# Raw Bass kernel for layernorm, linear-attention retrieval and an int8 dense layer: folded weights, split float32r matmuls, hand-written semaphores on five engines

A Trainium2 kernel in raw Bass, reviewed for correctness before it was run.

## The reference

~~~python
import numpy as np
import jax
import jax.numpy as jnp
def _softmax(x, axis=-1):
    return jax.nn.softmax(x, axis=axis)
def _gelu(x):
    return jax.nn.gelu(x, approximate=True)
def _silu(x):
    return jax.nn.silu(x)
def _sigmoid(x):
    return jax.nn.sigmoid(x)
def _layernorm(x, axis=-1, eps=1e-05):
    m = jnp.mean(x, axis=axis, keepdims=True)
    v = jnp.var(x, axis=axis, keepdims=True)
    return (x - m) / jnp.sqrt(v + eps)
def _scatter_add(tgt, idx, src, axis=0):
    return tgt.at[idx].add(src)
def _segment_sum(src, seg, n):
    return jax.ops.segment_sum(src, seg, n)
kernel_name = 'mk_prb_d1_jaxref_r8_0ee447'
def setup_inputs(seed: int=0):
    np.random.seed(seed)
    _w = jnp.asarray
    def _L0_attn_setup():
        import jax, jax.numpy as jnp
        import numpy as np
        B, S, HID = (2, 512, 512)
        H, HKV, D = (32, 8, 128)
        G = H // HKV
        EPS = 1e-06
        def _reference_tuple_inner(hidden_states, Wq, bq, Wk, bk, Wv, bv, Wo, M, z):
            b, s, _ = hidden_states.shape
            q = (hidden_states @ Wq.T + bq).reshape(b, s, H, D)
            k = (hidden_states @ Wk.T + bk).reshape(b, s, HKV, D)
            v = (hidden_states @ Wv.T + bv).reshape(b, s, HKV, D)
            sig_q = jax.nn.elu(q) + 1.0
            sig_k = jax.nn.elu(k) + 1.0
            q_sel = sig_q[:, :, ::G, :]
            num = jnp.einsum('bshd,hde->bshe', q_sel, M)
            den = jnp.einsum('bshd,hd->bsh', q_sel, z)[..., None] + EPS
            retrieved = num / den
            out_heads = jnp.repeat(retrieved, G, axis=2)
            output = out_heads.reshape(b, s, H * D) @ Wo.T
            M_new = M + jnp.einsum('bshd,bshe->hde', sig_k, v)
            z_new = z + sig_k.sum(axis=(0, 1))
            return (output, M_new, z_new)
        key = jax.random.key(seed)
        ks = jax.random.split(key, 10)
        s = 0.02
        return {'hidden_states': jax.random.normal(ks[0], (B, S, HID), jnp.float32), 'Wq': jax.random.normal(ks[1], (H * D, HID), jnp.float32) * s, 'bq': jnp.zeros((H * D,), jnp.float32), 'Wk': jax.random.normal(ks[2], (HKV * D, HID), jnp.float32) * s, 'bk': jnp.zeros((HKV * D,), jnp.float32), 'Wv': jax.random.normal(ks[3], (HKV * D, HID), jnp.float32) * s, 'bv': jnp.zeros((HKV * D,), jnp.float32), 'Wo': jax.random.normal(ks[4], (HID, H * D), jnp.float32) * s, 'M': jax.random.normal(ks[5], (HKV, D, D), jnp.float32), 'z': jax.random.uniform(ks[6], (HKV, D), jnp.float32) * 100.0 + 1.0}
    _L0_attn_in = _L0_attn_setup()
    def _L0_ffn_setup():
        import jax, jax.numpy as jnp
        import numpy as np
        B, S, D_IN, D_OUT = (4, 256, 512, 512)
        key = jax.random.key(seed)
        k1, k2, k3, k4 = jax.random.split(key, 4)
        inputs = jax.random.normal(k1, (B, S, D_IN), dtype=jnp.float32)
        w = jax.random.randint(k2, (D_IN, D_OUT), -128, 127, dtype=jnp.int8)
        w_scale = jax.random.uniform(k3, (D_IN, D_OUT), dtype=jnp.float32, minval=0.001, maxval=0.02)
        b = jax.random.normal(k4, (D_OUT,), dtype=jnp.float32)
        return {'inputs': inputs, 'w': w, 'w_scale': w_scale, 'b': b}
    _L0_ffn_in = _L0_ffn_setup()
    _d = {'L0_attn_hidden_states': _L0_attn_in['hidden_states'], 'L0_attn_Wq': _L0_attn_in['Wq'], 'L0_attn_bq': _L0_attn_in['bq'], 'L0_attn_Wk': _L0_attn_in['Wk'], 'L0_attn_bk': _L0_attn_in['bk'], 'L0_attn_Wv': _L0_attn_in['Wv'], 'L0_attn_bv': _L0_attn_in['bv'], 'L0_attn_Wo': _L0_attn_in['Wo'], 'L0_attn_M': _L0_attn_in['M'], 'L0_attn_z': _L0_attn_in['z'], 'L0_ffn_w': _L0_ffn_in['w'], 'L0_ffn_w_scale': _L0_ffn_in['w_scale'], 'L0_ffn_b': _L0_ffn_in['b']}
    _x0 = _d['L0_attn_hidden_states']
    _d['L0_attn_hidden_states'] = jax.random.normal(jax.random.fold_in(jax.random.key(seed), 1), (8, 256, 512), dtype=_x0.dtype)
    del _x0
    return _d
def reference(L0_attn_hidden_states, L0_attn_Wq, L0_attn_bq, L0_attn_Wk, L0_attn_bk, L0_attn_Wv, L0_attn_bv, L0_attn_Wo, L0_attn_M, L0_attn_z, L0_ffn_w, L0_ffn_w_scale, L0_ffn_b):
    def _L0_attn_ref(hidden_states, Wq, bq, Wk, bk, Wv, bv, Wo, M, z):
        import jax, jax.numpy as jnp
        import numpy as np
        B, S, HID = (2, 512, 512)
        H, HKV, D = (32, 8, 128)
        G = H // HKV
        EPS = 1e-06
        def _reference_tuple_inner(hidden_states, Wq, bq, Wk, bk, Wv, bv, Wo, M, z):
            b, s, _ = hidden_states.shape
            q = (hidden_states @ Wq.T + bq).reshape(b, s, H, D)
            k = (hidden_states @ Wk.T + bk).reshape(b, s, HKV, D)
            v = (hidden_states @ Wv.T + bv).reshape(b, s, HKV, D)
            sig_q = jax.nn.elu(q) + 1.0
            sig_k = jax.nn.elu(k) + 1.0
            q_sel = sig_q[:, :, ::G, :]
            num = jnp.einsum('bshd,hde->bshe', q_sel, M)
            den = jnp.einsum('bshd,hd->bsh', q_sel, z)[..., None] + EPS
            retrieved = num / den
            out_heads = jnp.repeat(retrieved, G, axis=2)
            output = out_heads.reshape(b, s, H * D) @ Wo.T
            M_new = M + jnp.einsum('bshd,bshe->hde', sig_k, v)
            z_new = z + sig_k.sum(axis=(0, 1))
            return (output, M_new, z_new)
        return _reference_tuple_inner(hidden_states, Wq, bq, Wk, bk, Wv, bv, Wo, M, z)[0]
    def _L0_ffn_ref(inputs, w, w_scale, b):
        import jax, jax.numpy as jnp
        import numpy as np
        B, S, D_IN, D_OUT = (4, 256, 512, 512)
        w_deq = w.astype(jnp.float32) * w_scale
        out = jnp.einsum('bsd,df->bsf', inputs, w_deq)
        return out + b
    x = L0_attn_hidden_states
    xn = _layernorm(x, axis=-1)
    x = x + _L0_attn_ref(xn, L0_attn_Wq, L0_attn_bq, L0_attn_Wk, L0_attn_bk, L0_attn_Wv, L0_attn_bv, L0_attn_Wo, L0_attn_M, L0_attn_z) + _L0_ffn_ref(xn, L0_ffn_w, L0_ffn_w_scale, L0_ffn_b)
    return x
_drawn_inputs = setup_inputs
def setup_inputs(seed=0):
    import zlib
    import numpy as np
    out = dict(_drawn_inputs(seed))
    spreads = {'L0_attn_bq': (0.0, 2.0), 'L0_attn_bk': (0.0, 0.1), 'L0_attn_bv': (0.0, 0.1)}
    factors = {'L0_attn_Wq': 200.0, 'L0_attn_Wo': 200.0, 'L0_attn_M': 200.0, 'L0_attn_z': 200.0}
    for name, (base, spread) in spreads.items():
        noise = np.random.default_rng([zlib.crc32(name.encode()), seed]).standard_normal(out[name].shape)
        drawn = base * np.exp(spread * noise) if base else spread * noise
        out[name] = jnp.asarray(drawn.astype(out[name].dtype))
    for name, factor in factors.items():
        out[name] = (out[name] * factor).astype(out[name].dtype)
    return out
~~~

## The kernel

A first version; none has passed the check yet.

The kernel keeps only the query heads that the output uses and folds `M` and the four repeated `Wo` heads of each group into one matrix `P`, so attention becomes one product of the normalised feature map with `P`. Every large product runs as three float32r passes over high and low parts to stay close to fp32. Weight preparation is staged in the not yet loaded part of `x` and interleaved with the first four tiles. Five `Fori` trips of two tiles follow, with attention two tiles behind the query step and all ordering done by explicit semaphores.

~~~python
from contextlib import ExitStack
import concourse.bass as bass
from concourse import mybir
F32 = mybir.dt.float32
F32R = mybir.dt.float32r
I8 = mybir.dt.int8
ALU = mybir.AluOpType
ACT = mybir.ActivationFunctionType
AX = mybir.AxisListType
LN_EPS = 1e-5
DEN_EPS = 1e-6
def retrieval_and_dense(nc, x_d, Wq_d, bq_d, Wo_d, M_d, z_d, w_d, wscale_d, b_d, out_d):
    P = 128
    HID = x_d.shape[-1]
    G, D, _ = M_d.shape
    R = Wq_d.shape[0] // (G * D)
    K = HID // P
    E = G * D
    HALF = E // 2
    GH = G // 2
    NC = HID // P
    xr = x_d.rearrange("b s c -> (b s) c")
    T = xr.shape[0] // P
    AHEAD = 4
    LAG = 2
    SLOTS = 5
    PAIRS = (T - 2 - AHEAD) // 2
    EARLY = T - 2 * SLOTS
    assert P == D and HID == 512 and HALF == 512 and R == 4 and T == 16 and AHEAD < EARLY
    x_t = xr.rearrange("(t p) c -> t p c", p=P)
    out_t = out_d.rearrange("b s c -> (b s) c").rearrange("(t p) c -> t p c", p=P)
    wq_t = Wq_d.rearrange("(g r p) c -> p g r c", r=R, p=P)
    bq_g = bq_d.rearrange("(g r d) -> g r d", r=R, d=D)[:, 0, :]
    with ExitStack() as ctx:
        def sb(name, shape, dt=F32):
            return ctx.enter_context(nc.sbuf_tensor(name, shape, dt))
        def bank(name):
            return ctx.enter_context(nc.psum_tensor(name, [P, 512], F32))
        def sem(name):
            return ctx.enter_context(nc.semaphore(name))
        x = sb("x", [P, T, HID])
        xn = sb("xn", [P, HID])
        xT_hi = sb("xT_hi", [P, 2, K, P], F32R)
        xT_lo = sb("xT_lo", [P, 2, K, P], F32R)
        WqT_hi = sb("WqT_hi", [P, K, E], F32R)
        WqT_lo = sb("WqT_lo", [P, K, E], F32R)
        wd_hi = sb("wd_hi", [P, K, HID], F32R)
        wd_lo = sb("wd_lo", [P, K, HID], F32R)
        P_hi = sb("P_hi", [P, G, HID], F32R)
        P_lo = sb("P_lo", [P, G, HID], F32R)
        bq_b = sb("bq_b", [P, G, D])
        z_b = sb("z_b", [P, G, D])
        b_b = sb("b_b", [P, HID])
        tbuf = sb("tbuf", [P, 2, E])
        ebuf = sb("ebuf", [P, 2, E])
        a = sb("a", [P, 4, E])
        aT_hi = sb("aT_hi", [P, 2, G, P], F32R)
        aT_lo = sb("aT_lo", [P, 2, G, P], F32R)
        Wo_sum = sb("Wo_sum", [P, 2, G, D])
        WoT = sb("WoT", [P, 2, G, P])
        MT = sb("MT", [P, G, D])
        w_i8 = sb("w_i8", [P, K, HID], I8)
        ident = sb("ident", [P, P])
        neg_half = sb("neg_half", [P, 1])
        stats = sb("stats", [P, 6])
        meanvar = sb("meanvar", [P, 2, 2])
        vareps = sb("vareps", [P, 2, 1])
        rstd = sb("rstd", [P, 2, 1])
        den = sb("den", [P, G])
        den_e = sb("den_e", [P, G])
        rden = sb("rden", [P, G])
        def stage(slot):
            return x[:, EARLY + 2 * slot:EARLY + 2 * slot + 2, :].rearrange("p t c -> p (t c)")
        wscale = a[:, 0:2, :].rearrange("p s (k n) -> p (s k) n", n=HID)
        M_sb = a[:, 3, :].rearrange("p (g e) -> p g e", g=G)
        def a_slot(t, parity):
            return 2 + parity if isinstance(t, int) and t < LAG else parity
        xT_ps = bank("xT_ps")
        q_ps = [bank("q0_ps"), bank("q1_ps")]
        dense_ps = bank("dense_ps")
        aT_ps = [bank("aT0_ps"), bank("aT1_ps")]
        spare_ps = bank("spare_ps")
        attn_ps = bank("attn_ps")
        setup_ps = [aT_ps[0], aT_ps[1], spare_ps, attn_ps]
        x_in = [sem(f"x_in{t}") for t in range(EARLY)]
        x_rest_in = sem("x_rest_in")
        stage_in = [sem(f"stage_in{s}") for s in range(SLOTS)]
        w_in, wscale_in, bq_in, z_in, b_in, M_in = (
            sem(n) for n in ("w_in", "wscale_in", "bq_in", "z_in", "b_in", "M_in"))
        consts_set = sem("consts_set")
        stats_set = sem("stats_set")
        meanvar_ready = sem("meanvar_ready")
        vareps_ready = sem("vareps_ready")
        rstd_ready = sem("rstd_ready")
        xn_ready = sem("xn_ready")
        xT_filled = sem("xT_filled")
        xT_hi_ready = sem("xT_hi_ready")
        xT_lo_ready = sem("xT_lo_ready")
        setup_filled = sem("setup_filled")
        setup_copied = sem("setup_copied")
        setup_lo_ready = sem("setup_lo_ready")
        wd_ready = sem("wd_ready")
        wd_hi_ready = sem("wd_hi_ready")
        wd_lo_ready = sem("wd_lo_ready")
        pool_pairs = sem("pool_pairs")
        pool_summed = sem("pool_summed")
        dve_pairs = sem("dve_pairs")
        dve_summed = sem("dve_summed")
        q_filled = sem("q_filled")
        q_biased = sem("q_biased")
        qneg_ready = sem("qneg_ready")
        exp_ready = sem("exp_ready")
        s_ready = sem("s_ready")
        sz_ready = sem("sz_ready")
        den_ready = sem("den_ready")
        den_e_ready = sem("den_e_ready")
        rden_ready = sem("rden_ready")
        a_ready = sem("a_ready")
        xb_ready = sem("xb_ready")
        dense_filled = sem("dense_filled")
        dense_added = sem("dense_added")
        aT_filled = sem("aT_filled")
        aT_hi_ready = sem("aT_hi_ready")
        aT_lo_ready = sem("aT_lo_ready")
        attn_filled = sem("attn_filled")
        attn_added = sem("attn_added")
        stored = sem("stored")
        block = ctx.enter_context(nc.Block())
        WQ_USES = 2 * K
        M_USE = WQ_USES
        def wo_use(c):
            return M_USE + 2 + 4 * c
        USES = wo_use(NC)
        def lo_uses_before(u):
            return sum(1 for v in range(u) if v < WQ_USES or (v >= wo_use(0) and (v - wo_use(0)) % 4 >= 2))
        def has_lo(u):
            return lo_uses_before(u + 1) > lo_uses_before(u)
        def from_tile(t, n):
            return t >= n if isinstance(t, int) else True
        def tile(t):
            return x[:, bass.ds(t, 1), :].rearrange("p a c -> p (a c)")
        def wait_x(eng, t, parity):
            if isinstance(t, int) and t < EARLY:
                eng.wait_ge(x_in[t], 16)
            else:
                eng.wait_ge(x_rest_in, 8 * (t - parity) - 8 * EARLY + 16)
        @block.sync
        def _(sp):
            def load_x(t):
                sp.dma_start(x[:, t, :], x_t[t]).then_inc(x_in[t], 16)
            def load_wq(i):
                sp.dma_start(stage(i).rearrange("p (g c) -> p g c", g=2),
                             wq_t[:, 2 * i:2 * i + 2, 0, :]).then_inc(stage_in[i], 16)
            def load_wo(k):
                n = k + 4
                c, q = k // 4, k % 4
                if n - SLOTS >= 4:
                    old = n - SLOTS - 4
                    sp.wait_ge(pool_summed if old % 2 == 0 else dve_summed, old // 2 + 1)
                elif n >= SLOTS:
                    sp.wait_ge(setup_filled, ((n - SLOTS) // 2 + 1) * K)
                sp.dma_start(stage(n % SLOTS),
                             Wo_d[c * P:(c + 1) * P, q * 2 * R * D:(q + 1) * 2 * R * D]
                             ).then_inc(stage_in[n % SLOTS], 16)
            load_x(0)
            for i in range(4):
                load_wq(i)
            load_x(1)
            sp.dma_start(w_i8[:], w_d.rearrange("(k p) n -> p k n", p=P)).then_inc(w_in, 16)
            sp.dma_start(wscale, wscale_d.rearrange("(k p) n -> p k n", p=P)).then_inc(wscale_in, 16)
            sp.dma_start(bq_b[:], bq_g.unsqueeze(0).to_broadcast([P, G, D])).then_inc(bq_in, 16)
            load_x(2)
            sp.dma_start(z_b[:], z_d.unsqueeze(0).to_broadcast([P, G, D])).then_inc(z_in, 16)
            sp.dma_start(M_sb, M_d.rearrange("g d e -> d g e")).then_inc(M_in, 16)
            sp.dma_start(b_b[:], b_d.unsqueeze(0).to_broadcast([P, HID])).then_inc(b_in, 16)
            load_x(3)
            for k in range(4 * NC):
                load_wo(k)
                if k == 5:
                    load_x(4)
                if k == 9:
                    load_x(5)
            for s in range(SLOTS):
                last = 4 * NC - SLOTS + s
                slot = (last + 4) % SLOTS
                assert slot == s
                sp.wait_ge(pool_summed if last % 2 == 0 else dve_summed, last // 2 + 1)
                t = EARLY + 2 * s
                sp.dma_start(x[:, t:t + 2, :], x_t[t:t + 2].rearrange("t p c -> p t c")
                             ).then_inc(x_rest_in, 16)
                sp.wait_ge(x_rest_in, 16 * (s + 1))
            with sp.Fori(0, T) as t:
                sp.wait_ge(attn_added, t + 1)
                sp.dma_start(out_t[bass.ds(t, 1)].rearrange("t p c -> p (t c)"), tile(t)).then_inc(stored, 16)
            sp.wait_ge(stored, 16 * T)
        @block.gpsimd
        def _(pool):
            def rstd_of(t, parity):
                pool.wait_ge(vareps_ready, t + 1)
                if from_tile(t, 2):
                    pool.wait_ge(xn_ready, t - 1)
                nc.gpsimd.tensor_tensor(rstd[:, parity, :], vareps[:, parity, :], neg_half[:], ALU.pow
                                        ).then_inc(rstd_ready, 1)
            def add_b(t):
                if isinstance(t, int) and t == 0:
                    pool.wait_ge(b_in, 16)
                pool.wait_ge(xn_ready, t + 1)
                nc.gpsimd.tensor_tensor(tile(t), tile(t), b_b[:], ALU.add).then_inc(xb_ready, 1)
            def times_z(t, parity, h):
                cols = slice(h * HALF, (h + 1) * HALF)
                if isinstance(t, int) and t == 0 and h == 0:
                    pool.wait_ge(z_in, 16)
                pool.wait_ge(s_ready, 2 * t + h + 1)
                nc.gpsimd.tensor_tensor(ebuf[:, parity, cols], tbuf[:, parity, cols],
                                        z_b[:].rearrange("p g d -> p (g d)")[:, cols], ALU.mult
                                        ).then_inc(sz_ready, 1)
            def sum_wo(c):
                for q in (0, 2):
                    k = 4 * c + q
                    n = k + 4
                    v = stage(n % SLOTS).rearrange("p (g u v d) -> p g u v d", g=2, u=2, v=2)
                    if c >= 2 and q == 0:
                        pool.wait_ge(setup_filled, wo_use(c - 2) + 2)
                    pool.wait_ge(stage_in[n % SLOTS], 16 * (n // SLOTS + 1))
                    nc.gpsimd.tensor_tensor(v[:, :, :, 0, :], v[:, :, :, 0, :], v[:, :, :, 1, :], ALU.add
                                            ).then_inc(pool_pairs, 1)
                    pool.wait_ge(pool_pairs, k // 2 + 1)
                    nc.gpsimd.tensor_tensor(Wo_sum[:, c % 2, 2 * q:2 * q + 2, :], v[:, :, 0, 0, :],
                                            v[:, :, 1, 0, :], ALU.add).then_inc(pool_summed, 1)
            nc.gpsimd.memset(neg_half[:], -0.5).then_inc(consts_set, 1)
            nc.gpsimd.memset(ident[:], 0.0).then_inc(consts_set, 1)
            pool.wait_ge(consts_set, 2)
            nc.gpsimd.affine_select(out=ident[:], in_=ident[:], compare_op=ALU.not_equal, fill=1.0,
                                    base=0, pattern=[[-1, P]], channel_multiplier=1).then_inc(consts_set, 1)
            rstd_of(0, 0)
            rstd_of(1, 1)
            def q_step(t, parity, stats_ahead=True):
                if stats_ahead:
                    rstd_of(t + 2, parity)
                add_b(t)
                for h in range(2):
                    times_z(t, parity, h)
            for t in range(AHEAD):
                q_step(t, t % 2)
                sum_wo(t)
            with pool.Fori(0, PAIRS) as i:
                t = AHEAD + 2 * i
                for j in range(2):
                    q_step(t + j, j)
            for t in range(T - 2, T):
                q_step(t, t % 2, stats_ahead=False)
        @block.scalar
        def _(act):
            def copy_xT_hi(t, parity):
                act.wait_ge(xT_filled, t + 1)
                if from_tile(t, 2):
                    act.wait_ge(dense_filled, t - 1)
                nc.scalar.activation(xT_hi[:, parity, :, :].rearrange("p k r -> p (k r)"), xT_ps[:], ACT.Copy
                                     ).then_inc(xT_hi_ready, 1)
            def exp_of(t, parity, h):
                cols = slice(h * HALF, (h + 1) * HALF)
                act.wait_ge(q_biased, 2 * t + h + 1)
                if from_tile(t, 2):
                    act.wait_ge(den_ready, t - 1)
                nc.scalar.activation(ebuf[:, parity, cols], tbuf[:, parity, cols], ACT.Relu, scale=-1.0
                                     ).then_inc(qneg_ready, 1)
                act.wait_ge(qneg_ready, 2 * t + h + 1)
                nc.scalar.activation(ebuf[:, parity, cols], ebuf[:, parity, cols], ACT.Exp, scale=-1.0
                                     ).then_inc(exp_ready, 1)
            def copy_aT_hi(t, parity, h):
                act.wait_ge(aT_filled, 2 * t + h + 1)
                if from_tile(t, 2):
                    act.wait_ge(attn_filled, t - 1)
                nc.scalar.activation(aT_hi[:, parity, h * GH:(h + 1) * GH, :].rearrange("p g r -> p (g r)"),
                                     aT_ps[h][:], ACT.Copy).then_inc(aT_hi_ready, 1)
            def copy_setup(u, out):
                act.wait_ge(setup_filled, u + 1)
                nc.scalar.activation(out, setup_ps[u % 4][:].rearrange("p (g c) -> p g c", g=4), ACT.Copy
                                     ).then_inc(setup_copied, 1)
            copy_xT_hi(0, 0)
            for u in range(WQ_USES):
                h, k = u // K, u % K
                copy_setup(u, WqT_hi[:, k, h * HALF:(h + 1) * HALF].rearrange("p (g c) -> p g c", g=4))
            def q_step(t, parity, next_x=True):
                if next_x:
                    copy_xT_hi(t + 1, 1 - parity)
                for h in range(2):
                    exp_of(t, parity, h)
            for t in range(AHEAD):
                copy_xT_hi(t + 1, (t + 1) % 2)
                if t == 0:
                    for j in range(2):
                        ks = slice(j * K // 2, (j + 1) * K // 2)
                        act.wait_ge(wd_ready, j + 1)
                        nc.scalar.activation(wd_hi[:, ks, :], wscale[:, ks, :], ACT.Copy).then_inc(wd_hi_ready, 1)
                exp_of(t, t % 2, 0)
                if t > 0:
                    c = t - 1
                    if c >= 2:
                        act.wait_ge(setup_filled, wo_use(c - 2) + 4)
                    for h in range(2):
                        copy_setup(wo_use(c) + h, WoT[:, c % 2, h * GH:(h + 1) * GH, :])
                exp_of(t, t % 2, 1)
                if t == 0:
                    for h in range(2):
                        copy_setup(M_USE + h, MT[:, h * GH:(h + 1) * GH, :])
                else:
                    for h in range(2):
                        copy_setup(wo_use(c) + 2 + h, P_hi[:, h * GH:(h + 1) * GH, c * P:(c + 1) * P])
            c = NC - 1
            act.wait_ge(setup_filled, wo_use(c - 2) + 4)
            for h in range(2):
                copy_setup(wo_use(c) + h, WoT[:, c % 2, h * GH:(h + 1) * GH, :])
            for h in range(2):
                copy_setup(wo_use(c) + 2 + h, P_hi[:, h * GH:(h + 1) * GH, c * P:(c + 1) * P])
            def o_step(t, parity):
                for h in range(2):
                    copy_aT_hi(t, parity, h)
            for t in range(LAG):
                o_step(t, t % 2)
            with act.Fori(0, PAIRS) as i:
                t = AHEAD + 2 * i
                for j in range(2):
                    o_step(t + j - LAG, j)
                    q_step(t + j, j)
            for t in range(T - 2, T):
                o_step(t - LAG, t % 2)
                q_step(t, t % 2, next_x=t + 1 < T)
            for t in range(T - LAG, T):
                o_step(t, t % 2)
        @block.vector
        def _(dve):
            def statistics(t, parity):
                wait_x(dve, t, parity)
                nc.vector.bn_stats(stats[:], tile(t)).then_inc(stats_set, 1)
            def mean_and_variance(t, parity):
                nc.vector.bn_aggr(meanvar[:, parity, :], stats[:]).then_inc(meanvar_ready, 1)
            def variance_eps(t, parity):
                dve.wait_ge(meanvar_ready, t + 1)
                if from_tile(t, 2):
                    dve.wait_ge(rstd_ready, t - 1)
                nc.vector.tensor_scalar_add(vareps[:, parity, :], meanvar[:, parity, 1:2], LN_EPS
                                            ).then_inc(vareps_ready, 1)
            def normalise(t, parity):
                dve.wait_ge(rstd_ready, t + 1)
                if from_tile(t, 1):
                    dve.wait_ge(xT_filled, t)
                nc.vector.tensor_scalar(xn[:], tile(t), meanvar[:, parity, 0:1], rstd[:, parity, :],
                                        ALU.subtract, ALU.mult).then_inc(xn_ready, 1)
            def split_xT_lo(t, parity):
                dve.wait_ge(xT_hi_ready, t + 1)
                if from_tile(t, 2):
                    dve.wait_ge(dense_filled, t - 1)
                nc.vector.tensor_tensor(xT_lo[:, parity, :, :].rearrange("p k r -> p (k r)"), xT_ps[:],
                                        xT_hi[:, parity, :, :].rearrange("p k r -> p (k r)").bitcast(F32),
                                        ALU.subtract).then_inc(xT_lo_ready, 1)
            def setup_lo(u, out, hi):
                dve.wait_ge(setup_copied, u + 1)
                nc.vector.tensor_tensor(out, setup_ps[u % 4][:].rearrange("p (g c) -> p g c", g=4),
                                        hi.bitcast(F32), ALU.subtract).then_inc(setup_lo_ready, 1)
            def add_bias(t, parity, h):
                cols = slice(h * HALF, (h + 1) * HALF)
                if isinstance(t, int) and t == 0 and h == 0:
                    dve.wait_ge(bq_in, 16)
                dve.wait_ge(q_filled, 2 * t + h + 1)
                nc.vector.tensor_tensor(tbuf[:, parity, cols], q_ps[h][:],
                                        bq_b[:].rearrange("p g d -> p (g d)")[:, cols], ALU.add
                                        ).then_inc(q_biased, 1)
            def make_s(t, parity, h):
                cols = slice(h * HALF, (h + 1) * HALF)
                dve.wait_ge(exp_ready, 2 * t + h + 1)
                nc.vector.scalar_tensor_tensor(tbuf[:, parity, cols], tbuf[:, parity, cols], 0.0,
                                               ebuf[:, parity, cols], ALU.max, ALU.add).then_inc(s_ready, 1)
            def denominator(t, parity):
                dve.wait_ge(sz_ready, 2 * t + 2)
                nc.vector.reduce_sum(den[:], ebuf[:, parity, :].rearrange("p (g d) -> p g d", g=G), AX.X
                                     ).then_inc(den_ready, 1)
                dve.wait_ge(den_ready, t + 1)
                nc.vector.tensor_scalar_add(den_e[:], den[:], DEN_EPS).then_inc(den_e_ready, 1)
                dve.wait_ge(den_e_ready, t + 1)
                nc.vector.reciprocal(rden[:], den_e[:]).then_inc(rden_ready, 1)
            def make_a(t, parity):
                if isinstance(t, int) and t == 1:
                    dve.wait_ge(setup_filled, M_USE + 2)
                if isinstance(t, int) and t in (2, 3):
                    dve.wait_ge(wd_hi_ready, 2)
                if from_tile(t, 4):
                    dve.wait_ge(aT_filled, 2 * t - 2)
                dve.wait_ge(rden_ready, t + 1)
                nc.vector.tensor_tensor(a[:, a_slot(t, parity), :].rearrange("p (g d) -> p g d", g=G),
                                        tbuf[:, parity, :].rearrange("p (g d) -> p g d", g=G),
                                        rden[:].unsqueeze(2).to_broadcast([P, G, D]), ALU.mult
                                        ).then_inc(a_ready, 1)
            def add_dense(t):
                dve.wait_ge(dense_filled, t + 1)
                dve.wait_ge(xb_ready, t + 1)
                nc.vector.tensor_tensor(tile(t), dense_ps[:], tile(t), ALU.add).then_inc(dense_added, 1)
            def split_aT_lo(t, parity, h):
                gs = slice(h * GH, (h + 1) * GH)
                dve.wait_ge(aT_hi_ready, 2 * t + h + 1)
                if from_tile(t, 2):
                    dve.wait_ge(attn_filled, t - 1)
                nc.vector.tensor_tensor(aT_lo[:, parity, gs, :].rearrange("p g r -> p (g r)"), aT_ps[h][:],
                                        aT_hi[:, parity, gs, :].rearrange("p g r -> p (g r)").bitcast(F32),
                                        ALU.subtract).then_inc(aT_lo_ready, 1)
            def add_attn(t):
                dve.wait_ge(attn_filled, t + 1)
                dve.wait_ge(dense_added, t + 1)
                nc.vector.tensor_tensor(tile(t), attn_ps[:], tile(t), ALU.add).then_inc(attn_added, 1)
            def sum_wo(c):
                for q in (1, 3):
                    k = 4 * c + q
                    n = k + 4
                    v = stage(n % SLOTS).rearrange("p (g u v d) -> p g u v d", g=2, u=2, v=2)
                    if c >= 2 and q == 1:
                        dve.wait_ge(setup_filled, wo_use(c - 2) + 2)
                    dve.wait_ge(stage_in[n % SLOTS], 16 * (n // SLOTS + 1))
                    nc.vector.tensor_tensor(v[:, :, :, 0, :], v[:, :, :, 0, :], v[:, :, :, 1, :], ALU.add
                                            ).then_inc(dve_pairs, 1)
                    dve.wait_ge(dve_pairs, k // 2 + 1)
                    nc.vector.tensor_tensor(Wo_sum[:, c % 2, 2 * q:2 * q + 2, :], v[:, :, 0, 0, :],
                                            v[:, :, 1, 0, :], ALU.add).then_inc(dve_summed, 1)
            def P_split(c):
                for h in range(2):
                    gs, ns = slice(h * GH, (h + 1) * GH), slice(c * P, (c + 1) * P)
                    setup_lo(wo_use(c) + 2 + h, P_lo[:, gs, ns], P_hi[:, gs, ns])
            for t in range(2):
                statistics(t, t)
                dve.wait_ge(stats_set, t + 1)
                mean_and_variance(t, t)
                variance_eps(t, t)
            normalise(0, 0)
            split_xT_lo(0, 0)
            normalise(1, 1)
            for u in range(WQ_USES):
                h, k = u // K, u % K
                cs = slice(h * HALF, (h + 1) * HALF)
                setup_lo(u, WqT_lo[:, k, cs].rearrange("p (g c) -> p g c", g=4),
                         WqT_hi[:, k, cs].rearrange("p (g c) -> p g c", g=4))
            dve.wait_ge(w_in, 16)
            dve.wait_ge(wscale_in, 16)
            for j in range(2):
                ks = slice(j * K // 2, (j + 1) * K // 2)
                nc.vector.tensor_tensor(wscale[:, ks, :], w_i8[:, ks, :], wscale[:, ks, :], ALU.mult
                                        ).then_inc(wd_ready, 1)
            def q_step(t, parity, stats_ahead=True, next_x=True):
                if stats_ahead:
                    statistics(t + 2, parity)
                    dve.wait_ge(stats_set, t + 3)
                add_bias(t, parity, 0)
                if stats_ahead:
                    mean_and_variance(t + 2, parity)
                    variance_eps(t + 2, parity)
                if next_x:
                    split_xT_lo(t + 1, 1 - parity)
                if isinstance(t, int) and t == 0:
                    for j in range(2):
                        ks = slice(j * K // 2, (j + 1) * K // 2)
                        dve.wait_ge(wd_hi_ready, j + 1)
                        nc.vector.tensor_tensor(wd_lo[:, ks, :], wscale[:, ks, :], wd_hi[:, ks, :].bitcast(F32),
                                                ALU.subtract).then_inc(wd_lo_ready, 1)
                if from_tile(t, 1):
                    denominator(t - 1, 1 - parity)
                add_bias(t, parity, 1)
                if from_tile(t, 1):
                    make_a(t - 1, 1 - parity)
                if stats_ahead:
                    normalise(t + 2, parity)
                for h in range(2):
                    make_s(t, parity, h)
                add_dense(t)
            def o_start(t, parity):
                for h in range(2):
                    split_aT_lo(t, parity, h)
            for t in range(AHEAD):
                q_step(t, t % 2)
                sum_wo(t)
                if t > 0:
                    P_split(t - 1)
            P_split(NC - 1)
            for t in range(LAG):
                o_start(t, t % 2)
                add_attn(t)
            with dve.Fori(0, PAIRS) as i:
                t = AHEAD + 2 * i
                for j in range(2):
                    o_start(t + j - LAG, j)
                    q_step(t + j, j)
                    add_attn(t + j - LAG)
            for t in range(T - 2, T):
                o_start(t - LAG, t % 2)
                q_step(t, t % 2, stats_ahead=False, next_x=t + 1 < T)
                add_attn(t - LAG)
            denominator(T - 1, (T - 1) % 2)
            make_a(T - 1, (T - 1) % 2)
            for t in range(T - LAG, T):
                o_start(t, t % 2)
                add_attn(t)
        @block.tensor
        def _(pe):
            def transpose_x(t):
                if isinstance(t, int) and t == 0:
                    pe.wait_ge(consts_set, 3)
                pe.wait_ge(xn_ready, t + 1)
                if from_tile(t, 1):
                    pe.wait_ge(xT_lo_ready, t)
                for k in range(K):
                    last = nc.tensor.transpose(xT_ps[:, k * P:(k + 1) * P], xn[:, k * P:(k + 1) * P], ident[:])
                last.then_inc(xT_filled, 1)
            def three_passes(out, xs, ws):
                n = len(xs)
                for i, ((x_hi, x_lo), (w_hi, w_lo)) in enumerate(zip(xs, ws)):
                    nc.tensor.matmul(out, x_hi, w_hi, start=(i == 0), stop=False)
                    nc.tensor.matmul(out, x_hi, w_lo, start=False, stop=False)
                    last = nc.tensor.matmul(out, x_lo, w_hi, start=False, stop=(i == n - 1))
                return last
            def xT_parts(parity):
                return [(xT_hi[:, parity, k, :], xT_lo[:, parity, k, :]) for k in range(K)]
            def product_q(t, parity, h):
                cols = slice(h * HALF, (h + 1) * HALF)
                pe.wait_ge(xT_lo_ready, t + 1)
                if isinstance(t, int) and t == 0:
                    pe.wait_ge(setup_lo_ready, (h + 1) * K)
                if from_tile(t, 1):
                    pe.wait_ge(q_biased, 2 * t - 1 + h)
                three_passes(q_ps[h][:], xT_parts(parity),
                             [(WqT_hi[:, k, cols], WqT_lo[:, k, cols]) for k in range(K)]).then_inc(q_filled, 1)
            def product_dense(t, parity):
                if isinstance(t, int) and t == 0:
                    pe.wait_ge(wd_lo_ready, 2)
                if from_tile(t, 1):
                    pe.wait_ge(dense_added, t)
                three_passes(dense_ps[:], xT_parts(parity),
                             [(wd_hi[:, k, :], wd_lo[:, k, :]) for k in range(K)]).then_inc(dense_filled, 1)
            def transpose_a(t, parity):
                pe.wait_ge(a_ready, t + 1)
                for h in range(2):
                    if from_tile(t, 1):
                        pe.wait_ge(aT_lo_ready, 2 * t - 1 + h)
                    for i in range(GH):
                        g = h * GH + i
                        last = nc.tensor.transpose(aT_ps[h][:, i * P:(i + 1) * P],
                                                   a[:, a_slot(t, parity), g * D:(g + 1) * D], ident[:])
                    last.then_inc(aT_filled, 1)
            def product_attn(t, parity):
                pe.wait_ge(aT_lo_ready, 2 * t + 2)
                if from_tile(t, 1):
                    pe.wait_ge(attn_added, t)
                three_passes(attn_ps[:], [(aT_hi[:, parity, g, :], aT_lo[:, parity, g, :]) for g in range(G)],
                             [(P_hi[:, g, :], P_lo[:, g, :]) for g in range(G)]).then_inc(attn_filled, 1)
            def setup_free(u):
                if u >= 4:
                    if has_lo(u - 4):
                        pe.wait_ge(setup_lo_ready, lo_uses_before(u - 4) + 1)
                    else:
                        pe.wait_ge(setup_copied, u - 3)
            def transposes(u, blocks):
                setup_free(u)
                for i, block_in in enumerate(blocks):
                    last = nc.tensor.transpose(setup_ps[u % 4][:, i * P:(i + 1) * P], block_in, ident[:])
                last.then_inc(setup_filled, 1)
            def transpose_wq():
                for u in range(WQ_USES):
                    h, k = u // K, u % K
                    if k == 0:
                        for i in (2 * h, 2 * h + 1):
                            pe.wait_ge(stage_in[i], 16)
                    transposes(u, [stage(2 * h + i // 2)[:, (i % 2) * HID + k * P:(i % 2) * HID + (k + 1) * P]
                                   for i in range(GH)])
            def transpose_m():
                pe.wait_ge(M_in, 16)
                for h in range(2):
                    transposes(M_USE + h, [M_sb[:, h * GH + i, :] for i in range(GH)])
            def transpose_wo(c):
                pe.wait_ge(pool_summed, 2 * c + 2)
                pe.wait_ge(dve_summed, 2 * c + 2)
                for h in range(2):
                    transposes(wo_use(c) + h, [Wo_sum[:, c % 2, h * GH + i, :] for i in range(GH)])
            def product_P(c):
                for h in range(2):
                    u = wo_use(c) + 2 + h
                    pe.wait_ge(setup_copied, wo_use(c) + h + 1)
                    setup_free(u)
                    for i in range(GH):
                        g = h * GH + i
                        last = nc.tensor.matmul(setup_ps[u % 4][:, i * P:(i + 1) * P], MT[:, g, :],
                                                WoT[:, c % 2, g, :], start=True, stop=True)
                    last.then_inc(setup_filled, 1)
            transpose_x(0)
            transpose_wq()
            for t in range(AHEAD):
                product_q(t, t % 2, 0)
                transpose_x(t + 1)
                product_q(t, t % 2, 1)
                if t > 0:
                    transpose_wo(t - 1)
                product_dense(t, t % 2)
                if t == 0:
                    transpose_m()
                else:
                    product_P(t - 1)
            transpose_wo(NC - 1)
            product_P(NC - 1)
            pe.wait_ge(setup_lo_ready, lo_uses_before(USES))
            for t in range(LAG):
                transpose_a(t, t % 2)
                product_attn(t, t % 2)
            with pe.Fori(0, PAIRS) as i:
                t = AHEAD + 2 * i
                for j in range(2):
                    transpose_a(t + j - LAG, j)
                    product_q(t + j, j, 0)
                    transpose_x(t + j + 1)
                    product_q(t + j, j, 1)
                    product_dense(t + j, j)
                    product_attn(t + j - LAG, j)
            for t in range(T - 2, T):
                transpose_a(t - LAG, t % 2)
                product_q(t, t % 2, 0)
                if t + 1 < T:
                    transpose_x(t + 1)
                product_q(t, t % 2, 1)
                product_dense(t, t % 2)
                product_attn(t - LAG, t % 2)
            for t in range(T - LAG, T):
                transpose_a(t, t % 2)
                product_attn(t, t % 2)
_INS = ["L0_attn_hidden_states", "L0_attn_Wq", "L0_attn_bq", "L0_attn_Wo", "L0_attn_M", "L0_attn_z",
        "L0_ffn_w", "L0_ffn_w_scale", "L0_ffn_b"]
def kernel(**inputs):
    import numpy as np
    import concourse.bacc as bacc
    from concourse.bass_utils import run_bass_kernel_spmd
    nc = bacc.Bacc("TRN2", target_bir_lowering=False, num_devices=1)
    arrays, args = {}, []
    for name in _INS:
        v = np.ascontiguousarray(inputs[name])
        arrays[f"in_{name}"] = v
        args.append(nc.dram_tensor(f"in_{name}", v.shape, mybir.dt.from_np(v.dtype), kind="ExternalInput").ap())
    shape = inputs["L0_attn_hidden_states"].shape
    out = nc.dram_tensor("out", shape, F32, kind="ExternalOutput").ap()
    retrieval_and_dense(nc, *args, out)
    result = run_bass_kernel_spmd(nc, [arrays], core_ids=[0])
    return result.results[0]["out"]
~~~

## The check

The check is the build for the chip, then a run in the instruction-level simulator with its race detector on. The run must end, and the outputs must be finite and agree with the reference within bounds. The ways it can end:

A. it passes
B. a data race: two accesses to the same memory (SBUF, PSUM or DRAM) that nothing orders, a PSUM bank conflict among them
C. a semaphore race: a wait that different increments can meet, or an increment or clear that is not ordered with a wait and can change what the wait sees
D. deadlock or hang: instructions wait on each other for ever, whether the build finds the cycle, the simulator stops, or the run times out
E. NaN or inf turns up in an output or on the way
F. wrong values: finite, but they differ from the reference by more than the check allows
G. a read of memory that was never written or still holds another tile's data, or an access out of bounds
H. the build refuses the kernel: no space, an operand or instruction that the hardware rules do not allow, or a check of the builder such as low-precision accumulation
I. the chip stops the program with an error

## The review, before the run

**Space.** The large SBUF tensors sum to 207,360 bytes per partition, plus a few hundred for the small ones. That is about 203 KiB, under the roughly 208 KiB that the Trainium skill's SBUF page calls usable. The eight `bank(...)` calls fill PSUM exactly. About 56 semaphores are used.

**Staging slots in `x[6:16]`.**
- `load_wo(k)` uses slot `(k+4)%5`. For k=1..4 it waits `setup_filled` at 4, 4, 8, 8, after the Wq transposes that read those slots.
- From k=5 it waits for the sum of `k-5`. Pool owns even k and DVE odd k, and `old // 2 + 1` matches both counters.
- `stage_in` reaches 64 on slot 4 (n=4, 9, 14, 19), as `16 * (n // SLOTS + 1)` expects.
- Final x loads wait for k=11..15. They are serialised by `sp.wait_ge(x_rest_in, 16 * (s + 1))`, so partial DMA counts cannot mix.
- `wait_x` gives 16 for tiles 6 and 7, 32 for 8 and 9, up to 80.

**Setup banks.**
- PE fills uses u=0..25 in order: Wq 0-7, M 8-9, then four per column block. ACT copies in the same order.
- DVE makes 8+8 low parts, and `lo_uses_before(26)` is 16.
- u=12 waits `setup_copied` 9; u=16 waits `setup_lo_ready` 9, the low part of u=12.
- Before the aT and attn banks change role, PE waits `setup_lo_ready` 16. `product_P(3)` had already waited `setup_copied` 24, which covers u=23 in `attn_ps`.

**The shared tensor `a`.**
- wscale occupies slots 0-1 and M slot 3. Tiles 0 and 1 use slots 2 and 3; later tiles use their parity.
- Tile 1 waits `setup_filled` 10. Tile 2 waits `wd_hi_ready` 2.
- Tile 3 is made inside the loop, where the integer test is false. DVE has already passed the `wd_hi_ready` wait, and slot 1 is correct there.
- Tile 4 waits `aT_filled` 6, which is tile 2 transposed.

**Steady-state buffers.**
- `xT_hi`/`xT_lo` are rewritten after `dense_filled` t-1; `aT_hi`/`aT_lo` after `attn_filled` t-1.
- `ebuf` is rewritten after `den_ready` t-1. `tbuf` is safe from Pool's read because `denominator(t-2)` waited `sz_ready`.
- `xn` waits `xT_filled` t; `rstd` waits `xn_ready` t-1; `vareps` waits `rstd_ready` t-1.
- ACT reads `xT_ps` and `aT_ps` first, DVE reads after the hi semaphore, and PE refills after the lo semaphore. No two engines share a bank at once.
- Same-engine read-after-write chains carry waits: stats, meanvar, den, den_e, rden, pairs, `dense_added`. Same-engine write-after-read on `rden` is covered too: `reciprocal` waits `den_e_ready` t+1, whose increment comes from a DVE instruction after `make_a(t-1)`.

**Deadlock.** In trip t, PE needs `make_a(t-2)`, `split_xT_lo(t)` and `normalise(t+1)`, all from DVE's step t-1. `sum_wo(c)` needs SP loads released by the Wq transposes or by earlier sums, and from c=2 also `setup_filled` at `wo_use(c-2) + 2`, which is PE's `transpose_wo(c-2)`. Tiles 4 and 5 load after k=5 and k=9, which do not depend on the steps that consume them. The tail covers tiles 14 and 15 once each, without statistics.

**Layout and numerics.**
- Head `4g` comes from `wq_t[:, ..., 0, :]`; `Wo` columns split as (g, u, v, d) with r = 2u+v.
- `MT` is [e,d] and `WoT` is [e,n], so the product is [d,n] as `product_attn` needs.
- `max(q,0) + exp(-relu(-q))` equals elu+1 and cannot overflow. The denominator is a sum of nonnegative terms plus 1e-6.
- The accumulating three-pass groups each own a bank and start once; `product_P`'s four start-and-stop matmuls use disjoint columns and nothing accumulates across them.

**Least trusted.** The builder surface deserves the least trust: register expressions in `wait_ge`, Pool `ALU.pow`, and `out_t[bass.ds(t, 1)].rearrange("t p c -> p (t c)")`. That rearrange merges a size-one outer dimension whose stride is not 512. All look legitimate, but the code alone cannot settle them. Same-engine write-after-read under the race detector comes next.

Chances: A 64%, B 8%, C 4%, D 4%, E 1%, F 5%, G 2%, H 11%, I 1%.

Forecast: A

## The result

The version passed the check.

## Why

The version passed, so the ordering, the values and the builder surface all held in that run. The slips below were not run.

**Staging inside `x`.** Five slots in tiles 6 to 15 hold `Wq` and `Wo` blocks before the real tiles arrive.
- From k=5, reuse of a slot by a `Wo` block waits for the sum that read it, `sp.wait_ge(pool_summed if old % 2 == 0 else dve_summed, old // 2 + 1)` with `old` = k-5. Pool sums even k and DVE odd k, so the choice follows the reader.
- Naming the other counter would let a DMA overwrite a block still being summed.
- The five closing loads share `x_rest_in`. `sp.wait_ge(x_rest_in, 16 * (s + 1))` keeps one in flight at a time. Without it, early completions of a later load could meet `wait_x` for an earlier tile.

**PSUM banks with two roles.** `aT_ps` and `attn_ps`, together with `spare_ps`, first carry the 26 setup uses.
- A refill waits for the last reader of use u-4: the DVE low part where there is one, otherwise the ACT copy. Use 12 waits `setup_copied` 9, and use 16 waits `setup_lo_ready` 9.
- At the change of role `pe.wait_ge(setup_lo_ready, lo_uses_before(USES))` waits for 16, so uses 24 and 25 have left `aT_ps`. Use 23, the last in `attn_ps`, was covered by the `setup_copied` 24 wait in `product_P(3)`.
- Counting only the copies would let PE refill a bank that DVE still reads.

**The shared tensor `a`.**
- Slots 0 and 1 hold `wscale` and slot 3 holds M, so tiles 0 and 1 go to slots 2 and 3. Tile 1 waits `setup_filled` 10, after the M transposes.
- Tile 2 waits `wd_hi_ready` 2. Tile 3 is made in the first loop trip, where `isinstance` is false, so it skips that wait, but DVE has already passed it.
- From tile 4 on, `dve.wait_ge(aT_filled, 2 * t - 2)` covers the transpose of tile t-2 in the same slot.

**Feature buffers.** `tbuf` and `ebuf` alternate by parity.
- Pool's read of `tbuf` for t-2 ends before `denominator(t-2)` passes `sz_ready`, and `add_bias(t)` follows that on DVE.
- ACT rewrites `ebuf` only after `den_ready` t-1.

**Same-engine reads.** `den`, `den_e`, the pair sums and `meanvar` each have a wait between writer and reader. `make_a` reads the `tbuf` that `make_s` wrote through a longer chain: `s_ready` to Pool, `sz_ready` back to DVE.

**Numbers.** `Exp` takes the negated Relu of -q, so it never sees a positive argument even with `Wq` scaled by 200. The large products keep hi·hi, hi·lo and lo·hi. `P` itself is made from fp32 operands.

**Not settled.** One passing run shows neither the distance from the bounds nor which waits are needed. No earlier version and no run with a part left out is shown.

## On a chip

The pass does not settle accuracy on silicon: the Trainium skill's "ScalarE: Activation LUTs" page reports measured `exp` errors of up to 165 ULP for inputs in [1,2), a range this kernel's nonpositive arguments do not enter, while Pool's `ALU.pow` and the float32r passes have no chip accuracy figures in anything shown. Bank sharing between PE, ACT and DVE is ordered by semaphores in the code, but no chip run is shown.

## The review in hindsight

The forecast was right. It rested mainly on numeric checking of the three places where memory changes role: the `x` slots ("From k=5 it waits for the sum of `k-5`", with both counters matched), the setup banks with uses 12 and 16 worked out, and the slots of `a`, including the tile 3 case that escapes the integer test.

The deadlock paragraph was thinner than the rest. It followed PE's needs back to DVE and the loads back to the sums, but did not place ACT's stream. That stream mixes `copy_xT_hi(t + 1, ...)`, `exp_of` and the setup copies in one queue. Comparing its order with PE's would have strengthened the point: in steps 1 to 3 PE runs `transpose_x(t + 1)`, `transpose_wo(t - 1)` and `product_P(t - 1)` in that order, and ACT copies their results in that order.

The Pool in-place `add_b` on `tile(t)` was also not traced. It starts after `xn_ready` t+1, and `add_dense` waits `xb_ready`, so it falls between `normalise` and `add_dense`.

The doubts about the builder surface could not be closed from the code, and the review said so; the run closed them for this build.

## What to carry to other kernels

When memory has a second life, as staging inside a later buffer or as a PSUM bank with two roles, list the last reader of the first life on each engine and check that the first writer of the second is ordered after every one of them. Where an index may be a Python integer or a loop register, list which branch each early tile takes, since an integer test silently changes inside a loop. Where a wait must tell one DMA from another, keep one DMA in flight per semaphore, and put a wait between a VectorE write and a dependent VectorE read: the Trainium skill's "DMA: Bandwidth & Descriptors" and "VectorE: DVE Perf Modes" pages report stale reads without them.
